# Two-layer edge-conditioned graph network with a per-destination softmax layer

A Trainium2 kernel in raw Bass, and a series of changes to it. Each change is traced through the code, then its result is given.

Five engine programs run side by side, ordered only by semaphores. In the first layer the sync engine loads 50 chunks of 1000 edges, the gpsimd engine gathers source rows and scatters sums into `agg_tab`, and the tensor, scalar and vector engines compute messages and segment sums. The second layer takes 200 steps of two 125-edge columns; `run_slots` issues them as 25 turns of eight slots, and each stage handles a step a fixed number of slots after it enters. The stages hand over through eight PSUM banks and rotating SBUF buffers, most waits inside the loops have a threshold computed from the step or chunk number, and `Chain` numbers the vector engine's waits on its own results. Rows at the edge of a column go to `row_tab` and are combined at the end for segments that cross columns.

## The inputs

The reference program's inputs, by name, type and shape:

~~~text
x: float32 [100000, 16]
src: int32 [50000]
dst: int32 [50000]
edge_attr_16: float32 [50000, 16]
edge_attr_8: float32 [50000, 8]
L0_gnn_W1: float32 [8, 64]
L0_gnn_b1: float32 [64]
L0_gnn_W2: float32 [64, 256]
L0_gnn_b2: float32 [256]
L0_gnn_root: float32 [16, 16]
L0_gnn_bias: float32 [16]
L0_gnn_ln_w: float32 [16]
L0_gnn_ln_b: float32 [16]
L1_gnn_W_msg: float32 [16, 256]
L1_gnn_b_msg: float32 [256]
L1_gnn_W_attn: float32 [16, 256]
L1_gnn_b_attn: float32 [256]
~~~

## The kernel

This version passes the check below. Parts that the changes do not touch are left out, as marked.

~~~python
from contextlib import ExitStack
import concourse.bass as bass
from concourse import mybir
F32 = mybir.dt.float32
I32 = mybir.dt.int32
BF16 = mybir.dt.bfloat16
ALU = mybir.AluOpType
ACT = mybir.ActivationFunctionType
X = mybir.AxisListType.X
N = 100000
E = 50000
C = 16
P = 125
T = E // P
CT = 8
CE = CT * P
NCH = T // CT
NP = N // P
NS = NP // NCH
W = C * C
HID = 64
K8 = 8
ENDS = 2 * T
EP = 100
EG = ENDS // EP
SPLITC = E // 8 // (NCH // 2)
NB = 10
NN = NP // NB
EPS = 1e-5
SKIP = float(1 << 20)
BIG = 3.0e38
LINKS1 = 52
STEPS = NCH * 4
class Chain:
    def __init__(self, sem):
        self.sem, self.count, self.loop = sem, 0, None
    def next(self):
        self.count += 1
        if self.loop is None:
            return self.count
        i, first, per = self.loop
        return i * per + (self.count - first * per)
    def enter(self, i, first, per):
        self.loop = (i, first, per)
        self.start = self.count
    def leave(self, times):
        per = self.loop[2]
        assert self.count - self.start == per, (self.count, self.start, per)
        self.count = self.start + times * per
        self.loop = None
def gnn_kernel(nc, x, src_cols, dst, dst_cols, ends, end_cols, ea16T, ea8T, W1, b1, W2, b2, root, bias, ln_w, ln_b,
               Wm, bm, Wa, ba, ident, fold, out, part=2):
    agg_tab = nc.dram_tensor("agg_tab", [N, C + 1], F32, kind="Internal").ap()
    ft_tab = nc.dram_tensor("ft_tab", [N, C], F32, kind="Internal").ap()
    x1_tab = nc.dram_tensor("x1_tab", [N, C], F32, kind="Internal").ap()
    stack_tab = nc.dram_tensor("stack_tab", [6 * C, E], BF16, kind="Internal").ap()
    flag_tab = nc.dram_tensor("flag_tab", [E], F32, kind="Internal").ap()
    row_tab = nc.dram_tensor("row_tab", [4, T, 2, W], F32, kind="Internal").ap()
    with ExitStack() as ctx:
        def sb(name, shape, dt=F32):
            return ctx.enter_context(nc.sbuf_tensor(name, shape, dt))
        def sem(name):
            return ctx.enter_context(nc.semaphore(name))
        def sem2(name):
            return [sem(f"{name}_even"), sem(f"{name}_odd")]
        hb = sb("hb", [P, NP * C])
# ... lines 67 to 86 left out
        ARENA = 27400
        arena = sb("arena", [128, ARENA])
        place = [0]
        def carve(rows, cols, dt=F32):
            words = cols if dt != BF16 else cols // 2
            a = arena[0:rows, place[0]:place[0] + words]
            place[0] += words
            assert place[0] <= ARENA, place[0]
            return a if dt == F32 else a.bitcast(dt)
# ... lines 96 to 151 left out
        base1 = place[0]
        Sm = [carve(P, CT * P).rearrange("p (t e) -> p t e", t=CT) for _ in range(2)]
        Lm = [carve(P, CT * P).rearrange("p (t e) -> p t e", t=CT) for _ in range(2)]
        En = [carve(P, 4 * W).rearrange("p (t m w) -> p t m w", t=2, m=2) for _ in range(8)]
        Mx = [carve(128, 4 * P).rearrange("p (h e) -> p h e", h=2) for _ in range(2)]
        MT = [carve(P, 2 * W).rearrange("p (t w) -> p t w", t=2) for _ in range(2)]
        dd = [carve(P, 2 * W).rearrange("p (t w) -> p t w", t=2) for _ in range(2)]
        ex = [carve(P, 2 * W).rearrange("p (t w) -> p t w", t=2) for _ in range(2)]
        lnd = [carve(P, 2 * W).rearrange("p (t w) -> p t w", t=2) for _ in range(2)]
        Rd = [carve(P, 2 * W).rearrange("p (t w) -> p t w", t=2) for _ in range(2)]
# ... lines 162 to 178 left out
        bank = [ctx.enter_context(nc.psum_tensor(f"bank{i}", [128, 512], F32)) for i in range(8)]
        s_const = sem("s_const")
        s_dload = sem("s_dload")
        s_zero = sem("s_zero")
        s_zeroed = sem("s_zeroed")
        s_flag = sem("s_flag")
        s_flagst = sem("s_flagst")
# ... lines 186 to 189 left out
        s_wstack = sem("s_wstack")
        s_dve = sem("s_dve")
        s_act = sem("s_act")
        s_cols = sem("s_cols")
        l0_in = sem2("l0_in")
        l0_got = sem2("l0_got")
        l0_z = sem("l0_z")
        l0_h = sem("l0_h")
        l0_w = sem("l0_w")
        l0_prod = sem("l0_prod")
        l0_hx = sem("l0_hx")
        l0_ht = sem("l0_ht")
        l0_htc = sem("l0_htc")
        l0_root = sem("l0_root")
        l0_rootc = sem("l0_rootc")
        l0_msg = sem("l0_msg")
        l0_seg = sem("l0_seg")
        l0_segc = sem("l0_segc")
        l0_put = sem2("l0_put")
        l0_gate = sem("l0_gate")
        sp_in = sem("sp_in")
        sp_done = sem("sp_done")
        sp_out = sem("sp_out")
        l0_run = sem("l0_run")
        l0_runT = sem("l0_runT")
        l0_runc = sem("l0_runc")
        l0_end = sem("l0_end")
        n_in = sem2("n_in")
        n_sq = sem("n_sq")
        n_sqd = sem("n_sqd")
        n_z = sem("n_z")
        n_silu = sem("n_silu")
        n_x1 = sem("n_x1")
        n_out = sem("n_out")
        l1_in = sem2("l1_in")
        l1_got = sem2("l1_got")
        l1_gate = sem("l1_gate")
        l1_sp = sem("l1_sp")
        l1_ones = sem("l1_ones")
        l1_pre = sem("l1_pre")
        l1_A = sem("l1_A")
        l1_e = sem("l1_e")
        l1_T = sem("l1_T")
        l1_M = sem("l1_M")
        l1_MT = sem("l1_MT")
        l1_MTc = sem("l1_MTc")
        l1_B = sem("l1_B")
        l1_d = sem("l1_d")
        l1_ex = sem("l1_ex")
        l1_D = sem("l1_D")
        l1_ln = sem("l1_ln")
        l1_R = sem("l1_R")
        l1_w = sem("l1_w")
        l1_F = sem("l1_F")
        l1_S = sem("l1_S")
        l1_L = sem("l1_L")
        l1_ac = sem("l1_ac")
        l1_rowd = sem2("l1_rowd")
        l1_rowl = sem2("l1_rowl")
        l1_rowa = sem2("l1_rowa")
        b_in = sem("b_in")
        b_row = sem("b_row")
        b_T = sem("b_T")
        b_Tc = sem("b_Tc")
        l1_Fc = sem("l1_Fc")
        l1_put = sem2("l1_put")
        b_d = sem("b_d")
        b_x = sem("b_x")
        b_q = sem("b_q")
        b_f = sem("b_f")
        b_fc = sem("b_fc")
        b_put = sem("b_put")
        f_in = [sem(f"f_in{k}") for k in range(3)]
        f_sum = sem("f_sum")
        f_out = [sem(f"f_out{k}") for k in range(3)]
        def wait_pos(eng, s, value):
            if not (isinstance(value, int) and value <= 0):
                eng.wait_ge(s, value)
        def valid(i, k):
            return not isinstance(i, int) or 0 <= 8 * i + k < STEPS
        def run_slots(eng, slot, chain=None, links=0):
            turns = STEPS // 8
            for k in range(8):
                slot(0, k)
            with eng.Fori(1, turns - 1) as i:
                if chain:
                    chain.enter(i, 1, links)
                for k in range(8):
                    slot(i, k)
            if chain:
                chain.leave(turns - 2)
            for k in range(8):
                slot(turns - 1, k)
            for k in range(5):
                slot(turns, k)
        def both(a):
            return a.rearrange("p (t w) -> p t w", t=2)
        block = ctx.enter_context(nc.Block())
        def bcast_rows(ap, rows, cols):
            return ap.rearrange("(a n) -> a n", a=1).broadcast_to([rows, cols])
        x_part = x.rearrange("(p n) c -> p (n c)", p=P)
        @block.sync
        def _(sp):
            for dst_ap, src_ap in (
                (d_i, dst_cols), (d_first, bcast_rows(dst_cols[0, :], P, T)),
                (d_last, bcast_rows(dst_cols[P - 1, :], P, T)), (dn, dst.rearrange("(p n) -> p n", p=100)),
                (e_b, bcast_rows(ends[0:ENDS], 128, ENDS)), (e_c, end_cols[0:EP, :]),
                (e_n, end_cols[EP:2 * EP, :]),
            ):
                sp.dma_start(dst_ap, src_ap).then_inc(s_dload, 16)
            sp.wait_ge(s_pad, 1)
            sp.dma_start(d_next[0:P - 1, :], dst_cols[1:P, :]).then_inc(s_dload, 16)
            for dst_ap, src_ap in (
                (ident_sb[:, :], ident), (fold_sb[:, :], fold), (w1_sb[:, :], W1),
                (b1_sb[:, :], b1.rearrange("(h a) -> h a", a=1)), (w2_sb[0:HID, :], W2),
                (w2_sb[HID:HID + 1, :], b2.rearrange("(a n) -> a n", a=1)),
# ... lines 306 to 315 left out
            def load(i, b):
                c = 2 * i + b
                if not (isinstance(i, int) and i == 0):
                    sp.wait_ge(l0_msg, c - 1)
                    sp.wait_ge(l0_seg, c - 1)
# ... lines 321 to 325 left out
                if b == 1:
                    if not (isinstance(i, int) and i == 0):
                        sp.wait_ge(sp_done, i)
                    sp.dma_start(spx, ea16T.rearrange("c (b n) -> (c b) n", b=8)[:, bass.ds(i * SPLITC, SPLITC)]
                                 ).then_inc(sp_in, 16)
            load(0, 0)
            load(0, 1)
            with sp.Fori(1, NCH // 2) as i:
                load(i, 0)
                load(i, 1)
            sp.wait_ge(l0_put[0], 128 * (NCH // 2))
            sp.wait_ge(l0_put[1], 128 * (NCH // 2))
            sp.wait_ge(l0_end, 16 * EG)
            sp.wait_ge(l0_rootc, NCH)
            sp.wait_ge(sp_out, 96 * (NCH // 2))
            for k in range(NB):
                if k >= 2:
                    sp.wait_ge(n_x1, k - 1)
                sp.dma_start(ag[k % 2].rearrange("p n c -> p (n c)"),
                             agg_tab.rearrange("(p n) c -> p (n c)", p=P)[:, k * NN * (C + 1):(k + 1) * NN * (C + 1)]
                             ).then_inc(n_in[k % 2], 16)
                sp.dma_start(xn[k % 2].rearrange("p n c -> p (n c)"), x_part[:, k * NN * C:(k + 1) * NN * C]
                             ).then_inc(n_in[k % 2], 16)
            if part == 1:
                return
            sp.wait_ge(n_x1, NB)
            sp.wait_ge(n_out, 16 * NB)
            def load1(i, k):
                c, b = 2 * i + k // 4, (k % 8) // 4
                wait_pos(sp, l1_A, 8 * (c - 1))
                sp.sem_inc(l1_sp, 1)
                wait_pos(sp, l1_M, 4 * (c - 1))
                sp.sem_inc(l1_sp, 1)
                sp.dma_start(src1[b], src_cols[:, bass.ds(c * CT, CT)]).then_inc(l1_in[b], 16)
                sp.dma_start(stk[b][0:6 * C, :], stack_tab[:, bass.ds(c * CE, CE)]).then_inc(l1_in[b], 16)
                sp.dma_start(flg[b], bcast_rows(flag_tab[bass.ds(c * CE, CE)], 128, CE)).then_inc(l1_in[b], 16)
                sp.dma_start(dsb[b], bcast_rows(dst[bass.ds(c * CE, CE)], P, CE)).then_inc(l1_in[b], 16)
            def rows_of(m, i, k):
                return row_tab[m, bass.ds(16 * i + 2 * k, 2), :, :].rearrange("t q w -> q t w")
            def slot(i, k):
                if k % 4 == 1 and valid(i, k + 3):
                    load1(i, k + 3)
                if valid(i, k - 3):
                    n, q = 8 * i + k - 3, (k - 3) % 2
                    sp.wait_ge(l1_d, n + 1)
                    sp.sem_inc(l1_sp, 1)
                    sp.dma_start(rows_of(0, i, k - 3), En[(k - 3) % 8][0:P:P - 1, :, 1, :]).then_inc(l1_rowd[q], 16)
                    sp.dma_start(rows_of(1, i, k - 3), dd[q][0:P:P - 1, :, :]).then_inc(l1_rowd[q], 16)
                if valid(i, k - 4):
                    n, q = 8 * i + k - 4, k % 2
                    sp.wait_ge(l1_ln, n + 1)
                    sp.sem_inc(l1_sp, 1)
                    sp.dma_start(rows_of(2, i, k - 4), lnd[q][0:P:P - 1, :, :]).then_inc(l1_rowl[q], 16)
                if valid(i, k - 5):
                    n, q = 8 * i + k - 5, (k - 5) % 2
                    sp.wait_ge(l1_ac, n + 1)
                    sp.sem_inc(l1_sp, 1)
                    sp.dma_start(rows_of(3, i, k - 5), both(arow[q])).then_inc(l1_rowa[q], 16)
            load1(0, 0)
            run_slots(sp, slot)
            for q in range(2):
                sp.wait_ge(l1_rowd[q], 16 * STEPS)
                sp.wait_ge(l1_rowl[q], 8 * STEPS)
                sp.wait_ge(l1_rowa[q], 8 * STEPS)
            sp.wait_ge(l1_F, STEPS)
            for m in range(4):
                sp.dma_start(rows4[m], row_tab[m, :, :, :].rearrange("t q w -> (t q) w")
                             .rearrange("(g p) w -> p g w", p=EP)).then_inc(b_in, 16)
            sp.wait_ge(l1_put[0], 128 * (NCH // 2))
            sp.wait_ge(l1_put[1], 128 * (NCH // 2))
            sp.wait_ge(b_put, 16 * EG)
            for k in range(NB + 2):
                if k < NB:
                    if k >= 3:
                        sp.wait_ge(f_out[k % 3], 16 * (k // 3))
                    sp.dma_start(fin[k % 3], ft_tab.rearrange("(p n) c -> p (n c)", p=P)[:, k * NN * C:(k + 1) * NN * C]
                                 ).then_inc(f_in[k % 3], 16)
                if k >= 2:
# ... lines 404 to 410 left out
        def _(pool):
            pool.memset(root_sb[:, :], 0.0).then_inc(s_root0, 1)
            pool.memset(zero, 0.0).then_inc(s_zero, 1)
            def gather(i, b):
                pool.wait_ge(l0_in[b], 64 * (i + 1))
                pool.sem_inc(l0_gate, 1)
                for t in range(CT):
                    pool.indirect_dma_start(out=xin[b][:, t, :], out_offset=None, in_=x,
                                            in_offset=bass.IndirectOffsetOnAxis(ap=src0[b][:, t:t + 1], axis=0)
                                            ).then_inc(l0_got[b], 16)
            def scatter(i, b):
                pool.wait_ge(l0_segc, 2 * i + b + 1)
                pool.sem_inc(l0_gate, 1)
                for t in range(CT):
                    pool.indirect_dma_start(out=agg_tab, out_offset=bass.IndirectOffsetOnAxis(ap=sc0[b][:, t:t + 1], axis=0),
                                            in_=segs[b][:, t, :], in_offset=None,
                                            bounds_check=N - 1, oob_is_err=False).then_inc(l0_put[b], 16)
            gather(0, 0)
            gather(0, 1)
            pool.wait_ge(s_zeroed, 64)
            with pool.Fori(1, NCH // 2) as i:
                scatter(i - 1, 0)
                gather(i, 0)
# ... lines 434 to 438 left out
            for g in range(EG):
                pool.indirect_dma_start(out=agg_tab, out_offset=bass.IndirectOffsetOnAxis(ap=idx_e[:, g:g + 1], axis=0),
                                        in_=end_seg[:, g, :], in_offset=None,
                                        bounds_check=N - 1, oob_is_err=False).then_inc(l0_end, 16)
# ... lines 443 to 450 left out
            def gather1(i, b):
                c = 2 * i + b
                pool.wait_ge(l1_in[b], 64 * (i + 1))
                if not (isinstance(i, int) and i == 0):
                    pool.wait_ge(l1_pre, c - 1)
                pool.sem_inc(l1_gate, 1)
                for t in range(CT):
                    pool.indirect_dma_start(out=rows1[b][:, t, :], out_offset=None, in_=x1_tab,
                                            in_offset=bass.IndirectOffsetOnAxis(ap=src1[b][:, t:t + 1], axis=0)
                                            ).then_inc(l1_got[b], 16)
            def scatter1(i, b):
                pool.wait_ge(l1_Fc, 2 * i + b + 1)
                pool.sem_inc(l1_gate, 1)
                for t in range(CT):
                    pool.indirect_dma_start(out=ft_tab, out_offset=bass.IndirectOffsetOnAxis(ap=sc1[b][:, t:t + 1], axis=0),
                                            in_=fts[b][:, t, :], in_offset=None,
                                            bounds_check=N - 1, oob_is_err=False).then_inc(l1_put[b], 16)
# ... lines 468 to 477 left out
            for g in range(EG):
                pool.indirect_dma_start(out=ft_tab, out_offset=bass.IndirectOffsetOnAxis(ap=idx_e[:, g:g + 1], axis=0),
                                        in_=end_ft[:, g, :], in_offset=None,
                                        bounds_check=N - 1, oob_is_err=False).then_inc(b_put, 16)
        @block.tensor
        def _(pe):
            pe.wait_ge(s_const, 16 * 28)
            pe.wait_ge(s_ones, 1)
            def weights(i, b, s):
                c = 2 * i + b
                if not (isinstance(i, int) and i == 0 and b == 0 and s < 2):
                    pe.wait_ge(l0_prod, 4 * c + s - 1)
                for k in range(2):
                    t = 2 * s + k
                    ins = pe.matmul(bank[s % 2][0:P, k * W:(k + 1) * W], hid[b][:, t * P:(t + 1) * P], w2_sb[:, :],
                                    start=True, stop=True)
                ins.then_inc(l0_w, 1)
            def chunk(i, b):
                c = 2 * i + b
                pe.wait_ge(l0_in[b], 64 * (i + 1))
                if not (isinstance(i, int) and i == 0 and b == 0):
                    pe.wait_ge(l0_h, c)
                for k in range(2):
                    ins = pe.matmul(bank[2 + k][0:HID, 0:CE // 2], w1_sb[:, :], ea8[b][:, k * CE // 2:(k + 1) * CE // 2],
                                    start=True, stop=True)
                ins.then_inc(l0_z, 1)
                pe.wait_ge(l0_h, c + 1)
                weights(i, b, 0)
                weights(i, b, 1)
                pe.wait_ge(l0_hx, c + 1)
                if not (isinstance(i, int) and i == 0 and b == 0):
                    pe.wait_ge(l0_htc, c)
                for g in range(2):
                    ins = pe.transpose(bank[4][:, g * 128:g * 128 + P],
                                       hx[:, CT + 8 * g:CT + 8 * g + 8, :].rearrange("p t c -> p (t c)"),
                                       ident_sb[0:P, 0:P])
                ins.then_inc(l0_ht, 1)
                weights(i, b, 2)
                weights(i, b, 3)
                pe.wait_ge(l0_htc, c + 1)
                if not (isinstance(i, int) and i == 0 and b == 0):
                    pe.wait_ge(l0_rootc, c)
                for g in range(2):
                    pe.matmul(bank[5][0:P, g * 128:(g + 1) * 128], hT[:, g, :], root_sb[:, :], start=True, stop=False)
                    ins = pe.matmul(bank[5][0:P, g * 128:(g + 1) * 128], ones_row[:, :], bias_row[:, :],
                                    start=False, stop=True)
                ins.then_inc(l0_root, 1)
                pe.wait_ge(l0_msg, c + 1)
                if not (isinstance(i, int) and i == 0 and b == 0):
                    pe.wait_ge(l0_segc, c)
                for t in range(CT):
                    pe.matmul(bank[6][0:P, t * (C + 1):(t + 1) * (C + 1)], S0[b][:, t, :], msg[b][:, t, :],
                              start=True, stop=True)
                    ins = pe.matmul(bank[7][0:C + 1, 2 * t:2 * t + 2], msg[b][:, t, :], S0[b][:, t, 0:P:P - 1],
                                    start=True, stop=True)
                ins.then_inc(l0_seg, 1)
            chunk(0, 0)
            chunk(0, 1)
            with pe.Fori(1, NCH // 2) as i:
                chunk(i, 0)
                chunk(i, 1)
            pe.wait_ge(l0_run, 1)
            for g in range(EG):
                ins = pe.transpose(bank[6][0:EP, g * (C + 1):(g + 1) * (C + 1)], bound0[:, g * EP:(g + 1) * EP],
                                   ident_sb[0:C + 1, 0:C + 1])
            ins.then_inc(l0_runT, 1)
            if part == 1:
                return
            pe.wait_ge(s_wstack, 16 * 9)
            pe.wait_ge(l1_ones, 1)
            pe.wait_ge(l0_runc, 1)
            def edge_weights(i, k):
                b, s = (k % 8) // 4, k % 4
                n = 8 * i + k
                if s == 0:
                    if isinstance(i, int):
                        pe.wait_ge(l1_in[b], 64 * (n // 8 + 1))
                    else:
                        pe.wait_ge(l1_in[b], 64 * (i + k // 8 + 1))
                for t in range(2):
                    wait_pos(pe, l1_e, 2 * n + t - 1)
                    pe.matmul(bank[t][0:P, :], stk[b][:, (2 * s + t) * P:(2 * s + t + 1) * P], wstack[:, :],
                              start=True, stop=True).then_inc(l1_A, 1)
            def slot(i, k):
                if valid(i, k):
                    edge_weights(i, k)
                if valid(i, k - 4):
                    n, q, b, s = 8 * i + k - 4, k % 2, ((k - 4) % 8) // 4, k % 4
                    pe.wait_ge(l1_ex, n + 1)
                    wait_pos(pe, l1_ln, n)
                    for t in range(2):
                        ins = pe.matmul(bank[5][0:P, t * W:(t + 1) * W], Sm[b][:, 2 * s + t, :], ex[q][:, t, :],
                                        start=True, stop=True)
                    ins.then_inc(l1_D, 1)
                if valid(i, k - 1):
                    n = 8 * i + k - 1
                    pe.wait_ge(l1_e, 2 * n + 2)
                    wait_pos(pe, l1_M, n)
                    for t in range(2):
                        for h in range(2):
                            ins = pe.transpose(bank[2][:, (2 * h + t) * P:(2 * h + t + 1) * P],
                                               En[(k - 1) % 8][:, t, 1, h * 128:(h + 1) * 128], ident_sb[0:P, 0:P])
                    ins.then_inc(l1_T, 1)
                if valid(i, k - 2):
                    n, q = 8 * i + k - 2, k % 2
                    pe.wait_ge(l1_M, n + 1)
                    wait_pos(pe, l1_MTc, n)
                    for t in range(2):
                        for h in range(2):
                            ins = pe.transpose(bank[3][0:P, (2 * t + h) * 128:(2 * t + h + 1) * 128],
                                               Mx[q][:, h, t * P:(t + 1) * P], ident_sb[:, :])
                    ins.then_inc(l1_MT, 1)
                if valid(i, k - 5):
                    n, q, b, s = 8 * i + k - 5, (k - 5) % 2, ((k - 5) % 8) // 4, (k - 5) % 4
                    pe.wait_ge(l1_w, n + 1)
                    wait_pos(pe, l1_ac, n)
                    if s == 0:
                        wait_pos(pe, l1_Fc, 2 * i + (k - 5) // 4)
                    for t in range(2):
                        tt = 2 * s + t
                        pe.matmul(bank[6][0:P, b * 128 + tt * C:b * 128 + (tt + 1) * C], Sm[b][:, tt, :], vr[q][:, t, :],
                                  start=True, stop=True)
                        ins = pe.matmul(bank[7][0:2, t * W:(t + 1) * W], Sm[b][:, tt, 0:P:P - 1], wv[q][:, t, :],
                                        start=True, stop=True)
                    ins.then_inc(l1_F, 1)
                if valid(i, k - 2):
                    n, q, b, s = 8 * i + k - 2, k % 2, ((k - 2) % 8) // 4, (k - 2) % 4
                    pe.wait_ge(l1_MTc, n + 1)
                    wait_pos(pe, l1_d, n)
                    if s == 0:
                        pe.wait_ge(l1_L, 2 * i + (k - 2) // 4 + 1)
                    for t in range(2):
                        ins = pe.matmul(bank[4][0:P, t * W:(t + 1) * W], Lm[b][:, 2 * s + t, :], MT[q][:, t, :],
                                        start=True, stop=True)
                    ins.then_inc(l1_B, 1)
            run_slots(pe, slot)
            pe.wait_ge(b_row, 2)
            pe.wait_ge(l1_Fc, NCH)
            for j in range(12):
                m, h, r = j // 4, j // 2 % 2, j % 2
                if j >= 8:
                    pe.wait_ge(b_Tc, j - 7)
                for g in range(4):
                    ins = pe.transpose(bank[j % 8][:, g * EP:(g + 1) * EP],
                                       rows4[(0, 2, 3)[m]][:, 4 * r + g, h * 128:(h + 1) * 128], ident_sb[0:EP, 0:EP])
                ins.then_inc(b_T, 1)
            pe.wait_ge(b_q, 1)
            for g in range(EG):
                for h in range(2):
                    ins = pe.matmul(bank[0][0:EP, g * C:(g + 1) * C], bm_a[:, h, g * EP:(g + 1) * EP], fold_sb[:, :],
                                    start=(h == 0), stop=(h == 1))
            ins.then_inc(b_f, 1)
        @block.scalar
        def _(act):
            act.wait_ge(s_zero, 1)
            for tab, w in ((agg_tab, C + 1), (ft_tab, C)):
                flat = tab.rearrange("(p n) c -> p (n c)", p=P)
                for k in range(2):
                    half = NP * w // 2
                    act.dma_start(flat[:, k * half:(k + 1) * half], zero[:, 0:half]).then_inc(s_zeroed, 16)
            act.wait_ge(s_flag, 1)
            act.dma_start(flag_tab.rearrange("(p n) -> p n", p=100), dq).then_inc(s_flagst, 16)
            act.wait_ge(s_wsplit, 1)
            for j, k in enumerate((0, 1, 0, 1, 2, 0)):
                act.dma_start(wstack[j * C:(j + 1) * C, :], wpart[0:C, k, :]).then_inc(s_wstack, 16)
            for k in range(3):
                act.dma_start(wstack[6 * C + k:6 * C + k + 1, :], wpart[C:C + 1, k, :]).then_inc(s_wstack, 16)
            act.wait_ge(s_const, 16 * 28)
            act.wait_ge(s_cols, 1)
            act.wait_ge(s_zeroed, 64)
            act.wait_ge(s_flagst, 16)
            def chunk(i, b):
                c = 2 * i + b
                act.wait_ge(l0_z, c + 1)
                if not (isinstance(i, int) and i == 0):
                    act.wait_ge(l0_w, 4 * (c - 1))
                z = [bank[2 + k][0:HID, 0:CE // 2] for k in range(2)]
                for k in range(2):
# ... lines 656 to 658 left out
                act.wait_ge(l0_ht, c + 1)
                if not (isinstance(i, int) and i == 0 and b == 0):
                    act.wait_ge(l0_root, c)
                nc.scalar.activation(hT, bank[4][:, 0:256].rearrange("p (g e) -> p g e", g=2)[:, :, 0:P],
# ... lines 663 to 666 left out
                act.wait_ge(l0_seg, c + 1)
                if not (isinstance(i, int) and i == 0):
                    act.wait_ge(l0_put[b], 128 * i)
                nc.scalar.activation(bound0[:, bass.ds(c * 2 * CT, 2 * CT)], bank[7][0:C + 1, 0:2 * CT], ACT.Copy)
# ... lines 671 to 678 left out
            chunk(0, 1)
            with act.Fori(1, NCH // 2) as i:
                chunk(i, 0)
                chunk(i, 1)
# ... lines 683 to 703 left out
            act.preload_act_table_set("natural_log_exp_and_others")
            def slot(i, k):
                if k == 0:
                    act.preload_act_table_set("natural_log_exp_and_others")
                if valid(i, k - 4):
                    n, q = 8 * i + k - 4, k % 2
                    act.wait_ge(l1_D, n + 1)
                    wait_pos(act, l1_rowl[q], 8 * (n - k % 2))
                    wait_pos(act, l1_w, n - 1)
                    nc.scalar.activation(lnd[q], both(bank[5][0:P, :]), ACT.Ln).then_inc(l1_ln, 1)
                    act.wait_ge(l1_ln, n + 1)
                    nc.scalar.activation(Rd[q], lnd[q], ACT.Exp, scale=-1.0).then_inc(l1_R, 1)
                if valid(i, k - 2):
                    n, q = 8 * i + k - 2, k % 2
                    act.wait_ge(l1_MT, n + 1)
                    wait_pos(act, l1_B, n - 1)
                    nc.scalar.activation(MT[q], both(bank[3][0:P, :]), ACT.Copy).then_inc(l1_MTc, 1)
                if k % 4 == 1 and valid(i, k - 1):
                    b, c = (k % 8) // 4, 2 * i + k // 4
                    act.wait_ge(l1_S, c + 1)
                    wait_pos(act, l1_B, 4 * (c - 1))
                    for t in range(CT):
                        ins = nc.scalar.activation(Lm[b][:, t, :], Sm[b][:, t, :], ACT.Copy,
                                                   scale=dc1[b][:, 1, t:t + 1])
                    ins.then_inc(l1_L, 1)
                if valid(i, k - 5):
                    n, q = 8 * i + k - 5, (k - 5) % 2
                    act.wait_ge(l1_F, n + 1)
                    wait_pos(act, l1_rowa[q], 8 * (n - (k - 5) % 2))
                    nc.scalar.activation(arow[q], bank[7][0:2, :], ACT.Copy).then_inc(l1_ac, 1)
                    if (k - 5) % 4 == 3:
                        b, c = ((k - 5) % 8) // 4, 2 * i + (k - 5) // 4
                        wait_pos(act, l1_put[b], 128 * (i + (k - 5) // 8))
                        nc.scalar.activation(fts[b].rearrange("p t c -> p (t c)"), bank[6][0:P, b * 128:(b + 1) * 128],
                                             ACT.Copy).then_inc(l1_Fc, 1)
                if valid(i, k - 2):
                    n, q = 8 * i + k - 2, k % 2
                    act.wait_ge(l1_d, n + 1)
                    wait_pos(act, l1_w, n - 1)
                    nc.scalar.activation(ex[q], dd[q], ACT.Exp).then_inc(l1_ex, 1)
            run_slots(act, slot)
            act.wait_ge(b_in, 64)
# ... lines 746 to 758 left out
        def _(dve):
            ch = Chain(s_dve)
            V = nc.vector
            def link(ins):
                ins.then_inc(s_dve, 1)
                dve.wait_ge(s_dve, ch.next())
            def rstd(y, v, t, total):
                link(V.tensor_scalar(v, total, 1.0 / C, EPS, ALU.mult, ALU.add))
                link(V.tensor_scalar(y.bitcast(I32), v.bitcast(I32), -0.5, 1597463007.0, ALU.mult, ALU.add))
                for _ in range(3):
                    link(V.scalar_tensor_tensor(t, y, -0.5, v, ALU.mult, ALU.mult))
                    link(V.tensor_tensor(t, t, y, ALU.mult))
                    link(V.scalar_tensor_tensor(y, t, 1.5, y, ALU.add, ALU.mult))
            def wide(a, rows):
                return a.rearrange("p (n a) -> p n a", a=1).broadcast_to([P, rows, C])
# ... lines 774 to 777 left out
            V.memset(ones_row[:, :], 1.0).then_inc(s_ones, 1)
            dve.wait_ge(s_dload, 16 * 8)
            link(V.tensor_copy(c1, d_i))
            link(V.tensor_copy(col_f[:, :, 0, :], c1.rearrange("p (c t) -> p c t", t=CT)))
# ... lines 782 to 812 left out
            R = CT + NS
            def layernorm(xi, b_c):
                tot, v, y, t = (st[:, k, :] for k in range(4))
                link(V.tensor_reduce(tot, xi, X, ALU.add))
                link(V.tensor_scalar(tot, tot, -1.0 / C, None, ALU.mult))
                link(V.tensor_tensor(xi, xi, wide(tot, R), ALU.add))
                link(V.tensor_tensor(sq, xi, xi, ALU.mult))
                link(V.tensor_reduce(tot, sq, X, ALU.add))
                rstd(y, v, t, tot)
                link(V.tensor_tensor(sq, xi, wide(y, R), ALU.mult))
# ... lines 823 to 917 left out
            def same_segment(i, b):
                c = 2 * i + b
                wait_pos(dve, l1_F, 4 * (c - 1))
                wait_pos(dve, l1_put[b], 128 * i)
                V.tensor_copy(sc1[b], col_i[:, bass.ds(c, 1), :].rearrange("p a t -> p (a t)"))
                V.tensor_tensor(Sm[b], dsb[b].rearrange("p (t e) -> p t e", e=P),
                                dc1[b][:, 0, :].rearrange("p (t a) -> p t a", a=1).broadcast_to([P, CT, P]),
                                ALU.is_equal).then_inc(l1_S, 1)
            def slot(i, k):
                if valid(i, k) and k % 4 == 0:
                    prelude(i, k // 4)
                if valid(i, k):
                    n, b, s = 8 * i + k, k // 4, k % 4
                    wait_pos(dve, l1_rowd[k % 2], 16 * (n - 6 - k % 2))
                    for t in range(2):
                        dve.wait_ge(l1_A, 2 * n + t + 1)
                        V.tensor_tensor(En[k % 8][:, t, :, :].rearrange("p m (i o) -> p m i o", o=C),
                                        bank[t][0:P, :].rearrange("p (m i o) -> p m i o", m=2, o=C),
                                        h1[b][:, 2 * s + t, :].rearrange("p (m i o) -> p m i o", m=1, o=1)
                                        .broadcast_to([P, 2, C, C]), ALU.mult).then_inc(l1_e, 1)
                if valid(i, k) and k % 4 == 1:
                    same_segment(i, k // 4)
                if valid(i, k - 1):
                    n, b, s, q = 8 * i + k - 1, ((k - 1) % 8) // 4, (k - 1) % 4, (k - 1) % 2
                    dve.wait_ge(l1_T, n + 1)
                    wait_pos(dve, l1_MT, n - 1)
                    for h in range(2):
                        ins = V.tensor_tensor_scan(Mx[q][:, h, :], flg[b][:, 2 * s * P:(2 * s + 2) * P],
                                                   bank[2][:, h * 2 * P:(h + 1) * 2 * P], 0.0, ALU.min, ALU.max)
                    ins.then_inc(l1_M, 1)
                if valid(i, k - 4):
                    n, q = 8 * i + k - 4, k % 2
                    dve.wait_ge(l1_R, n + 1)
                    wait_pos(dve, l1_F, n - 1)
                    link(V.tensor_tensor(at, ex[q], Rd[q], ALU.mult))
                    link(V.tensor_tensor(wv[q], at, En[(k - 4) % 8][:, :, 0, :], ALU.mult))
                    V.tensor_reduce(vr[q], wv[q].rearrange("p t (i o) -> p t o i", i=C), X, ALU.add).then_inc(l1_w, 1)
                if valid(i, k - 2):
                    n, q = 8 * i + k - 2, k % 2
                    dve.wait_ge(l1_B, n + 1)
                    wait_pos(dve, l1_ex, n - 1)
                    wait_pos(dve, l1_rowd[q], 16 * (n - k % 2))
                    V.tensor_tensor(dd[q], En[(k - 2) % 8][:, :, 1, :], both(bank[4][0:P, :]),
                                    ALU.subtract).then_inc(l1_d, 1)
            run_slots(dve, slot, ch, LINKS1)
            dve.wait_ge(b_in, 64)
            V.tensor_tensor(rows4[0], rows4[0], rows4[1], ALU.subtract).then_inc(b_row, 1)
            dve.wait_ge(b_Tc, 12)
            dve.wait_ge(l1_Fc, NCH)
            V.tensor_scalar(bm_nf, live_e[:, :], 2.0, -1.0, ALU.mult, ALU.add)
            link(V.tensor_scalar(bm_sf, same_e[:, :], 2.0, -1.0, ALU.mult, ALU.add))
# ... lines 969 to 991 left out
_OUTS = [((N, C), 'float32')]
PART = 2
def kernel(**inputs):
# ... lines 995 to 1002 left out
    sent = {
# ... lines 1004 to 1011 left out
        "fold": _np.tile(_np.eye(C, dtype=_np.float32), (8, 1)),
    }
    arrays, args = {}, []
    for name, value in sent.items():
        value = _np.ascontiguousarray(value)
        arrays[f"in_{name}_dram"] = value
        args.append(nc.dram_tensor(f"in_{name}_dram", value.shape, _mybir.dt.from_np(value.dtype),
                                   kind="ExternalInput").ap())
    for i, (shape, dtype) in enumerate(_OUTS):
        args.append(nc.dram_tensor(f"out_{i}_dram", shape, _mybir.dt.from_np(_np.dtype(dtype)),
# ... lines 1022 to 1026 left out
~~~

## The check

Each version is built for the chip and then run in the instruction-level simulator with its race detector on. The run must end, and the outputs must be finite and agree with the reference within bounds. A version can fail by a data race (a PSUM bank conflict among them), a semaphore race, a deadlock, NaN or inf, wrong values, a read of memory that it has not written, or a refusal by the build. The simulator fills memory that was never written with NaN and refuses most reads of bytes that still belong to an earlier tile.

## Change 1, to the kernel above

~~~diff
--- before.py
+++ after.py
@@ -224,7 +224,6 @@
         l1_in = sem2("l1_in")
         l1_got = sem2("l1_got")
         l1_gate = sem("l1_gate")
-        l1_sp = sem("l1_sp")
         l1_ones = sem("l1_ones")
         l1_pre = sem("l1_pre")
         l1_A = sem("l1_A")
@@ -353,9 +352,7 @@
             def load1(i, k):
                 c, b = 2 * i + k // 4, (k % 8) // 4
                 wait_pos(sp, l1_A, 8 * (c - 1))
-                sp.sem_inc(l1_sp, 1)
                 wait_pos(sp, l1_M, 4 * (c - 1))
-                sp.sem_inc(l1_sp, 1)
                 sp.dma_start(src1[b], src_cols[:, bass.ds(c * CT, CT)]).then_inc(l1_in[b], 16)
                 sp.dma_start(stk[b][0:6 * C, :], stack_tab[:, bass.ds(c * CE, CE)]).then_inc(l1_in[b], 16)
                 sp.dma_start(flg[b], bcast_rows(flag_tab[bass.ds(c * CE, CE)], 128, CE)).then_inc(l1_in[b], 16)
@@ -368,18 +365,15 @@
                 if valid(i, k - 3):
                     n, q = 8 * i + k - 3, (k - 3) % 2
                     sp.wait_ge(l1_d, n + 1)
-                    sp.sem_inc(l1_sp, 1)
                     sp.dma_start(rows_of(0, i, k - 3), En[(k - 3) % 8][0:P:P - 1, :, 1, :]).then_inc(l1_rowd[q], 16)
                     sp.dma_start(rows_of(1, i, k - 3), dd[q][0:P:P - 1, :, :]).then_inc(l1_rowd[q], 16)
                 if valid(i, k - 4):
                     n, q = 8 * i + k - 4, k % 2
                     sp.wait_ge(l1_ln, n + 1)
-                    sp.sem_inc(l1_sp, 1)
                     sp.dma_start(rows_of(2, i, k - 4), lnd[q][0:P:P - 1, :, :]).then_inc(l1_rowl[q], 16)
                 if valid(i, k - 5):
                     n, q = 8 * i + k - 5, (k - 5) % 2
                     sp.wait_ge(l1_ac, n + 1)
-                    sp.sem_inc(l1_sp, 1)
                     sp.dma_start(rows_of(3, i, k - 5), both(arow[q])).then_inc(l1_rowa[q], 16)
             load1(0, 0)
             run_slots(sp, slot)
~~~

The change deletes the semaphore `l1_sp` and every `sp.sem_inc(l1_sp, 1)` that stood after a wait in `load1` and in the sync engine's `slot`. Two things are to be checked: whether the waits on `l1_A` and `l1_M` by themselves build and hold back the four DMAs of `load1`, and whether each store to `row_tab` starts only after its own wait on `l1_d`, `l1_ln` or `l1_ac`.

`load1` keeps `wait_pos(sp, l1_A, 8 * (c - 1))` and `wait_pos(sp, l1_M, 4 * (c - 1))`, now directly before its four DMAs. Per step the tensor engine adds two to `l1_A` and the vector engine one to `l1_M`; at four steps per chunk the thresholds cover chunk `c - 2`, the last user of buffer `b`. The untouched `load` already has `l0_msg` and `l0_seg` waits side by side, and `sp.wait_ge(sp_done, i)` directly before a DMA in a loop. The Trainium skill, page "DMA: Bandwidth & Descriptors", says a wait is taken on the issuing sequencer before dispatch. The two waits build and hold the refills back, and no printed line waits on `l1_sp`.

In `slot`, the `En` and `dd` stores follow `sp.wait_ge(l1_d, n + 1)`, the `lnd` store `sp.wait_ge(l1_ln, n + 1)` and the `arow` store `sp.wait_ge(l1_ac, n + 1)`. Each semaphore rises once per step, on the subtraction into `dd`, the `ACT.Ln` into `lnd` and the copy into `arow`. The subtraction also reads that `En`. Count n + 1 therefore means that step n's rows are ready before their store starts.

Verdict: it passes the check.

Result: the version passed the check.

## Change 2, to the kernel above

~~~diff
--- before.py
+++ after.py
@@ -205,6 +205,7 @@
         l0_msg = sem("l0_msg")
         l0_seg = sem("l0_seg")
         l0_segc = sem("l0_segc")
+        l0_sc = sem("l0_sc")
         l0_put = sem2("l0_put")
         l0_gate = sem("l0_gate")
         sp_in = sem("sp_in")
@@ -241,6 +242,8 @@
         l1_R = sem("l1_R")
         l1_w = sem("l1_w")
         l1_F = sem("l1_F")
+        l1_idx = sem2("l1_idx")
+        l1_sc = sem("l1_sc")
         l1_S = sem("l1_S")
         l1_L = sem("l1_L")
         l1_ac = sem("l1_ac")
@@ -269,18 +272,18 @@
             return not isinstance(i, int) or 0 <= 8 * i + k < STEPS
         def run_slots(eng, slot, chain=None, links=0):
             turns = STEPS // 8
-            for k in range(8):
-                slot(0, k)
-            with eng.Fori(1, turns - 1) as i:
+            for k in range(16):
+                slot(k // 8, k % 8)
+            with eng.Fori(2, turns - 1) as i:
                 if chain:
-                    chain.enter(i, 1, links)
+                    chain.enter(i, 2, links)
                 for k in range(8):
                     slot(i, k)
             if chain:
-                chain.leave(turns - 2)
+                chain.leave(turns - 3)
             for k in range(8):
                 slot(turns - 1, k)
-            for k in range(5):
+            for k in range(6):
                 slot(turns, k)
         def both(a):
             return a.rearrange("p (t w) -> p t w", t=2)
~~~

The change declares `l0_sc`, `l1_idx` and `l1_sc`, unrolls the first two turns in `run_slots`, starts its loop at 2 and runs six tail slots. Two things are to be checked: whether `Chain` gives waits on `s_dve` that match the links completed before, inside and after the shortened loop, and whether every engine's `slot` issues each step exactly once, with nothing past `STEPS` in the sixth tail slot.

Inside the loop `Chain.next` returns `i * per + (self.count - first * per)`, which equals the count plus `(i - first) * per`. With `first` at 2, trip i = 2 goes on from the plain count left by the 16 unrolled slots, and each later trip adds 52. `eng.Fori(2, turns - 1)` covers i = 2 to 23, since turn 24 is issued after it. That is 22 trips, and `chain.leave(turns - 3)` adds 22 times 52 to `self.start`. The waits on `s_dve` match the links before, inside and after the loop.

The slots number 16 + 22 * 8 + 8 + 6 = 206, each issued once, as flat slots 0 to 205. A block for `k - d` handles step n at flat slot n + d with d at most 5, so step 199 ends at slot 204. Turn 1 with an integer i keeps its thresholds: `64 * (n // 8 + 1)` gives 128, as the loop form does. At i = 25, k = 5 the smallest step tested is 200, and `valid` requires less than `STEPS`, 200, so every block is skipped.

Verdict: it passes the check.

Result: the version passed the check.

## Change 3, on top of change 1

~~~diff
--- before.py
+++ after.py
@@ -586,7 +586,7 @@
                     pe.wait_ge(l1_w, n + 1)
                     wait_pos(pe, l1_ac, n)
                     if s == 0:
-                        wait_pos(pe, l1_Fc, 2 * i + (k - 5) // 4)
+                        wait_pos(pe, l1_Fc, 2 * i + (k - 5) // 4 - 1)
                     for t in range(2):
                         tt = 2 * s + t
                         pe.matmul(bank[6][0:P, b * 128 + tt * C:b * 128 + (tt + 1) * C], Sm[b][:, tt, :], vr[q][:, t, :],
~~~

The change lowers by one the `l1_Fc` count that the tensor engine awaits before a chunk's first matmuls into `bank[6]`. Two things are to be checked: whether those matmuls never access `bank[6]` while the scalar engine copies the previous chunk's half into `fts`, and whether the half at `b * 128` has been copied out for the chunk two earlier before it is overwritten.

Both halves of `bank[6]`, columns 0 to 127 and 128 to 255, lie in one 2 KiB bank on partitions 0 to 124. The scalar engine copies a half into `fts` after a chunk's fourth step and adds one to `l1_Fc`. For chunk 49, step 196, the tensor engine now waits for 48, while chunk 48's copy makes the 49th increment. Its `l1_ac` wait of 196 is met by step 195's `arow` copy, which stands just before that `fts` copy. Its `l1_w` wait needs `l1_R` for step 196, raised earlier in the same scalar slot. The `fts` copy also waits for `l1_put[0]`. Nothing orders chunk 49's matmuls after it.

The half at `b * 128` itself is safe: count 48 includes chunk 47, its previous user.

The two accesses use different columns, but the Trainium skill, page "PSUM — Partial Sum Buffer", says that two engines on one bank and quadrant collide even at disjoint columns. The matmul can write `bank[6]` during the scalar read, which can corrupt the copied values.

Verdict: it fails with a data race.

Result: the version failed with a data race.

~~~text
PsumBankConflict: PSUM bank conflict (core 0): PE WRITE(bank6) and the earlier Activation READ(bank6) both use PSUM bank 6, partitions 0-31, and nothing orders them: the earlier instruction is Activation instruction #1931 and engine PE is only synchronized with Activation instructions through #1930. Two engines may not access one 2048-byte PSUM bank within the same 32-partition quadrant at the same time, reads included and whether or not their bytes overlap (here partitions 0-124 on Activation and 0-124 on PE): the bank is one single-ported RAM per partition and the hardware does not arbitrate. On trn2 the NEFF runs to completion and NRT reports TRAINIUM_NC_ERROR_TYPE_PSUM_COLLISION (NRT_EXEC_COMPLETED_WITH_ERR, code 1004), a colliding read can return corrupted data and a colliding Activation or DVE write is mostly dropped; measured for every pairing of a PE write, an Activation read or write and a DVE read or write in one block, clean across quadrants and across banks. Order the two with a semaphore wait, or put them on different banks. (neuron-cc's scheduler fences such pairs, in a pass concourse does not run; Tile serializes the accesses to each PSUM bank.)
[cut]
~~~

## Change 4, to the kernel above

~~~diff
--- before.py
+++ after.py
@@ -551,9 +551,9 @@
                 n = 8 * i + k
                 if s == 0:
                     if isinstance(i, int):
-                        pe.wait_ge(l1_in[b], 64 * (n // 8 + 1))
+                        pe.wait_ge(l1_in[b], 48 * (n // 8 + 1))
                     else:
-                        pe.wait_ge(l1_in[b], 64 * (i + k // 8 + 1))
+                        pe.wait_ge(l1_in[b], 48 * (i + k // 8 + 1))
                 for t in range(2):
                     wait_pos(pe, l1_e, 2 * n + t - 1)
                     pe.matmul(bank[t][0:P, :], stk[b][:, (2 * s + t) * P:(2 * s + t + 1) * P], wstack[:, :],
@@ -629,12 +629,14 @@
             ins.then_inc(b_f, 1)
         @block.scalar
         def _(act):
+            def clear(tab, w, zeroed):
+                eighth = NP * w // 8
+                for k in range(8):
+                    act.dma_start(tab.rearrange("(p n) c -> p (n c)", p=P)[:, k * eighth:(k + 1) * eighth],
+                                  zero[:, 0:eighth]).then_inc(zeroed, 16)
             act.wait_ge(s_zero, 1)
-            for tab, w in ((agg_tab, C + 1), (ft_tab, C)):
-                flat = tab.rearrange("(p n) c -> p (n c)", p=P)
-                for k in range(2):
-                    half = NP * w // 2
-                    act.dma_start(flat[:, k * half:(k + 1) * half], zero[:, 0:half]).then_inc(s_zeroed, 16)
+            act.wait_ge(s_dload, 16 * 8)
+            clear(agg_tab, C + 1, s_zeroed)
             act.wait_ge(s_flag, 1)
             act.dma_start(flag_tab.rearrange("(p n) -> p n", p=100), dq).then_inc(s_flagst, 16)
             act.wait_ge(s_wsplit, 1)
~~~

The change lowers the tensor engine's `l1_in` thresholds from 64 to 48 per chunk and replaces the zeroing loop by eight `agg_tab` stores issued after a wait on `s_dload`. Two things are to be checked: whether `l1_in[b]` at the new threshold means that `stk[b]` has fully landed, and whether the waits on `s_zeroed` mean that `agg_tab` and `ft_tab` hold zeros before the scatters write them.

The four DMAs of `load1` each add 16 to `l1_in[b]`, 64 per chunk. A threshold of 48 can be met by `src1`, `flg` and `dsb` while `stk[b]` is still in flight, so `edge_weights` may read it too soon. The tensor engine gets there only after all 50 chunks of the first layer.

`clear` issues eight `agg_tab` stores of 16 increments on `s_zeroed`, 128 in all. `pool.wait_ge(s_zeroed, 64)` is unchanged and stands after two gathers, before the first `scatter`, so it is met before `edge_weights`. The Trainium skill, page "DMA: Bandwidth & Descriptors", says that DMA engines finish independently and that DMAs sharing a semaphore can fill each other's count. Any mix of the eight stores can supply 64, and slices 4 to 7 may not have landed. A `scatter` can then write a row that a late zero store erases.

`ft_tab` is not covered either: its two stores leave with the loop, and `clear` is called for `agg_tab` alone. The scatters are not ordered after the zeroing.

Verdict: it fails with a semaphore race.

Result: the version failed with a semaphore race.

~~~text
SemaphoreRace: Pool (I-800) waits for semaphore $103 s_zeroed >= 64, which can be met by Activation (I-2411) (incremented it to 16), Activation (I-2412) (incremented it to 32), Activation (I-2413) (incremented it to 48), Activation (I-2414) (incremented it to 64) and also by Activation (I-2415) (incremented it to 80), Activation (I-2416) (incremented it to 96), Activation (I-2417) (incremented it to 112), Activation (I-2418) (incremented it to 128): on hardware the wait may pass after either.
~~~

## Change 5, to the kernel above

~~~diff
--- before.py
+++ after.py
@@ -561,25 +561,18 @@
             def slot(i, k):
                 if valid(i, k):
                     edge_weights(i, k)
-                if valid(i, k - 4):
-                    n, q, b, s = 8 * i + k - 4, k % 2, ((k - 4) % 8) // 4, k % 4
-                    pe.wait_ge(l1_ex, n + 1)
-                    wait_pos(pe, l1_ln, n)
-                    for t in range(2):
-                        ins = pe.matmul(bank[5][0:P, t * W:(t + 1) * W], Sm[b][:, 2 * s + t, :], ex[q][:, t, :],
-                                        start=True, stop=True)
-                    ins.then_inc(l1_D, 1)
-                if valid(i, k - 1):
-                    n = 8 * i + k - 1
+                k -= 1
+                if valid(i, k):
+                    n = 8 * i + k
                     pe.wait_ge(l1_e, 2 * n + 2)
                     wait_pos(pe, l1_M, n)
                     for t in range(2):
                         for h in range(2):
                             ins = pe.transpose(bank[2][:, (2 * h + t) * P:(2 * h + t + 1) * P],
-                                               En[(k - 1) % 8][:, t, 1, h * 128:(h + 1) * 128], ident_sb[0:P, 0:P])
+                                               En[k % 4][:, t, 1, h * 128:(h + 1) * 128], ident_sb[0:P, 0:P])
                     ins.then_inc(l1_T, 1)
-                if valid(i, k - 2):
-                    n, q = 8 * i + k - 2, k % 2
+                if valid(i, k - 1):
+                    n, q, b, s = 8 * i + k - 1, (k - 1) % 2, ((k - 1) % 8) // 4, (k - 1) % 4
                     pe.wait_ge(l1_M, n + 1)
                     wait_pos(pe, l1_MTc, n)
                     for t in range(2):
@@ -587,12 +580,33 @@
                             ins = pe.transpose(bank[3][0:P, (2 * t + h) * 128:(2 * t + h + 1) * 128],
                                                Mx[q][:, h, t * P:(t + 1) * P], ident_sb[:, :])
                     ins.then_inc(l1_MT, 1)
-                if valid(i, k - 5):
-                    n, q, b, s = 8 * i + k - 5, (k - 5) % 2, ((k - 5) % 8) // 4, (k - 5) % 4
+                    pe.wait_ge(l1_MTc, n + 1)
+                    wait_pos(pe, l1_d, n)
+                    if s == 0:
+                        wait_pos(pe, l1_Fc, (n // 4 if isinstance(n, int) else 2 * i + (k - 1) // 4) - 1)
+                    for t in range(2):
+                        tt = 2 * s + t
+                        pe.matmul(bank[4][0:P, t * W:(t + 1) * W], Lm[b][:, tt, :], MT[q][:, t, :], start=True, stop=True)
+                        for h in range(2):
+                            ins = pe.matmul(bank[7][:, b * 96 + h * 16 + 2 * tt:b * 96 + h * 16 + 2 * tt + 2],
+                                            MT[q][:, t, h * 128:(h + 1) * 128], Lm[b][:, tt, 0:P:P - 1],
+                                            start=True, stop=True)
+                    ins.then_inc(l1_B, 1)
+                if valid(i, k - 2):
+                    n, q, b, s = 8 * i + k - 2, k % 2, ((k - 2) % 8) // 4, (k - 2) % 4
+                    pe.wait_ge(l1_ex, n + 1)
+                    wait_pos(pe, l1_ln, n)
+                    for t in range(2):
+                        tt = 2 * s + t
+                        pe.matmul(bank[5][0:P, t * W:(t + 1) * W], Sm[b][:, tt, :], ex[q][:, t, :], start=True, stop=True)
+                        for h in range(2):
+                            ins = pe.matmul(bank[7][:, b * 96 + 32 + h * 16 + 2 * tt:b * 96 + 32 + h * 16 + 2 * tt + 2],
+                                            ex[q][:, t, h * 128:(h + 1) * 128], Sm[b][:, tt, 0:P:P - 1],
+                                            start=True, stop=True)
+                    ins.then_inc(l1_D, 1)
+                if valid(i, k - 3):
+                    n, q, b, s = 8 * i + k - 3, (k - 3) % 2, ((k - 3) % 8) // 4, (k - 3) % 4
                     pe.wait_ge(l1_w, n + 1)
-                    wait_pos(pe, l1_ac, n)
-                    if s == 0:
-                        wait_pos(pe, l1_Fc, 2 * i + (k - 5) // 4)
                     for t in range(2):
                         tt = 2 * s + t
                         pe.matmul(bank[6][0:P, b * 128 + tt * C:b * 128 + (tt + 1) * C], Sm[b][:, tt, :], vr[q][:, t, :],
~~~

The change reorders the tensor engine's `slot`, reads `En` modulo 4, adds matmuls into `bank[7]` and alters or drops waits on `l1_ac` and `l1_Fc`. Two things are to be checked: whether `En[k % 4]` is the buffer that the vector engine filled for that step, and whether nothing overwrites `bank[7][0:2, :]` between the `l1_F` matmuls and the copy into `arow`.

The vector engine fills `En[k % 8]`, while the transposes read `En[k % 4]`: step 4 reads `En[0]`, which holds step 0. In `bank[7]`, the `l1_F` block loses `wait_pos(pe, l1_ac, n)`, and the added matmuls write rows 0 and 1 with no wait for the `arow` copy. Both places break, but only from the sixth slot, k = 5.

The hunk stops inside the `l1_F` block, so the old `if valid(i, k - 2):` block with its `bank[4]` matmuls and `ins.then_inc(l1_B, 1)` still ends `slot`. `l1_B` now rises twice per step. In slot k = 3, reduced to 2, the new block does step 1 and takes `l1_B` from 1 to 2. The vector engine's subtraction for step 1 awaits 2 and starts reading `bank[4]`. The tensor engine goes on to step 0's `l1_D` matmuls and then the old block for step 0. There `wait_pos(pe, l1_d, n)` with n = 0 emits nothing, and its `l1_MTc` and `l1_L` thresholds of 1 are already met. It rewrites `bank[4]` on the same partitions during that read, a bank collision.

Verdict: it fails with a data race.

Result: the version failed with a data race.

~~~text
PsumBankConflict: PSUM bank conflict (core 0): DVE READ(bank4) and the earlier PE WRITE(bank4) both use PSUM bank 4, partitions 0-31, and nothing orders them: the earlier instruction is PE instruction #1656 and engine DVE is only synchronized with PE instructions through #1648. Two engines may not access one 2048-byte PSUM bank within the same 32-partition quadrant at the same time, reads included and whether or not their bytes overlap (here partitions 0-124 on PE and 0-124 on DVE): the bank is one single-ported RAM per partition and the hardware does not arbitrate. On trn2 the NEFF runs to completion and NRT reports TRAINIUM_NC_ERROR_TYPE_PSUM_COLLISION (NRT_EXEC_COMPLETED_WITH_ERR, code 1004), a colliding read can return corrupted data and a colliding Activation or DVE write is mostly dropped; measured for every pairing of a PE write, an Activation read or write and a DVE read or write in one block, clean across quadrants and across banks. Order the two with a semaphore wait, or put them on different banks. (neuron-cc's scheduler fences such pairs, in a pass concourse does not run; Tile serializes the accesses to each PSUM bank.)
[cut]
~~~
